# A change to a kernel

A Trainium2 kernel in Tile for eight cores. Each change is traced through the code before it is run; then its result is given, and at the end why.

## The inputs

From the reference program:

~~~python
kernel_name = 'mk_xattn_ffn_d1_seqx_r8_16c7c4'
~~~

The reference program's inputs, by name, type and shape, before any split over the cores:

~~~text
x: bfloat16 [4, 256, 256]
ctx_1024: bfloat16 [4, 256, 128]
L0_xattn_in_proj_w: bfloat16 [256, 128]
L0_xattn_conv_w: bfloat16 [256, 1, 4]
L0_xattn_conv_b: bfloat16 [256]
L0_xattn_x_proj_w: bfloat16 [40, 256]
L0_xattn_dt_proj_w: bfloat16 [256, 8]
L0_xattn_dt_proj_b: bfloat16 [256]
L0_xattn_A_log: bfloat16 [256, 16]
L0_xattn_D: bfloat16 [256]
L0_ffn_gate_w: bfloat16 [256, 16]
L0_ffn_expert_bias: bfloat16 [16]
L0_ffn_shared_gate_w: bfloat16 [256, 128]
L0_ffn_shared_up_w: bfloat16 [256, 128]
L0_ffn_shared_down_w: bfloat16 [128, 256]
L0_ffn_experts_gate_up: bfloat16 [16, 256, 256]
L0_ffn_experts_down: bfloat16 [16, 128, 256]
~~~

## The kernel

This version passes the check below.

~~~python
from concourse import bass, mybir
from concourse.libnrt import get_dma_mask_from_physical, PhysicalAddress, logical_to_physical_core_id
BF = mybir.dt.bfloat16
F32 = mybir.dt.float32
AF = mybir.ActivationFunctionType
OP = mybir.AluOpType
EN = mybir.EngineType
def input_shard_spec():
    b = ("core_a", "core_b")
    return {
        "x": (b, "hbm", None),
        "ctx_1024": (b, None, None),
        "L0_xattn_dt_proj_w": ("hbm", None),
        "L0_xattn_dt_proj_b": ("hbm",),
        "L0_xattn_A_log": ("hbm", None),
        "L0_xattn_D": ("hbm",),
    }
def _phys(rank_on_chip, arm):
    first = arm.logical - arm.logical % 8
    return logical_to_physical_core_id(first + rank_on_chip, arm.node_id_4 & 1, trn_type="TRN2")
def kernel(tc, ins, outs):
    nc = tc.nc
    out = outs[0]
    V, S, T, G = nc.vector, nc.scalar, nc.tensor, nc.gpsimd
    w = {k[3:]: v for k, v in ins.items() if k.startswith("L0_")}
    order = {EN.PE, EN.Activation, EN.DVE, EN.Pool, EN.SP}
    with (
        tc.sbuf_pool(name="sb", bufs=1) as P,
        tc.sbuf_pool(name="rot", bufs=3) as R,
        tc.psum_pool(name="psb", bufs=6) as PB,
        tc.psum_pool(name="psa", bufs=1) as PA,
        tc.manual_schedule(engines=order),
    ):
        def bank(shape, dtype=F32):
            return PB.tile(shape, dtype, name="bank", tag="b")
        idt = P.tile([128, 128], BF, name="idt")
        G.memset(idt[:], 1.0)
        G.affine_select(out=idt[:], in_=idt[:], compare_op=OP.is_equal, fill=0.0, base=0,
                        pattern=[[-1, 128]], channel_multiplier=1)
        X = P.tile([128, 2, 128], BF, name="X")
        GA = P.tile([128, 3, 256], BF, name="GA")
        GB = P.tile([128, 4, 256], BF, name="GB")
        junk = P.tile([128, 512], BF, name="junk")
        V.memset(junk[:], 0.0)
        V.memset(GA[:].bitcast(mybir.dt.uint32), 0)
        V.memset(GB[:].bitcast(mybir.dt.uint32), 0)
        xin = P.tile([128, 2, 260], BF, name="xin")
        V.memset(xin[:, :, 0:3], 0.0)
        dA = P.tile([128, 3, 2, 256], F32, name="dA")
        V.memset(dA[:, :, :, 0:1], 0.0)
        def dummy(n, width=512):
            t = bank([128, 512])
            for _ in range(n):
                T.matmul(t[:, 0:width], lhsT=junk[:, 0:128], rhs=junk[:, 0:width], start=True, stop=True)
        cw = P.tile([128, 2, 4], BF, name="cw")
        inp = P.tile([128, 2, 128], BF, name="inp")
        ctx = P.tile([128, 2, 128], BF, name="ctx")
        xp = P.tile([40, 256], BF, name="xp")
        x = P.tile([128, 256], BF, name="x")
        dtw = P.tile([128, 8], BF, name="dtw")
        cb = P.tile([128, 2], BF, name="cb")
        dtb = P.tile([128, 1], BF, name="dtb")
        alog = P.tile([16, 128], BF, name="alog")
        dsk = P.tile([128, 1], BF, name="dsk")
        gw = P.tile([128, 2, 16], BF, name="gw")
        eb = P.tile([128, 16], BF, name="eb")
        wgu = P.tile([128, 17, 2, 256], BF, name="wgu")
        wdn = P.tile([128, 17, 256], BF, name="wdn")
        nc.sync.dma_start(ctx[:], ins["ctx_1024"].rearrange("o (c p) m -> p (o c) m", p=128))
        S.dma_start(inp[:], w["xattn_in_proj_w"].rearrange("(c p) m -> p c m", p=128))
        S.preload_act_table_set("silu_and_others")
        nc.sync.dma_start(cw[:], w["xattn_conv_w"].rearrange("(c p) o k -> p c (o k)", p=128))
        nc.sync.dma_start(xp[:], w["xattn_x_proj_w"][:, :])
        nc.sync.dma_start(dtw[:], w["xattn_dt_proj_w"][:, :])
        nc.sync.dma_start(cb[:], w["xattn_conv_b"].rearrange("(c p) -> p c", p=128), allow_slow_non_contiguous=True)
        nc.sync.dma_start(x[:], ins["x"].rearrange("o p d -> p (o d)"))
        nc.sync.dma_start(dtb[:], w["xattn_dt_proj_b"].rearrange("(p o) -> p o", o=1))
        nc.sync.dma_start(alog[:], w["xattn_A_log"].rearrange("(g e) n -> g (e n)", e=8))
        nc.sync.dma_start(dsk[:], w["xattn_D"].rearrange("(p o) -> p o", o=1))
        nc.sync.dma_start(gw[:], w["ffn_gate_w"].rearrange("(c p) e -> p c e", p=128))
        nc.sync.dma_start(eb[:], w["ffn_expert_bias"][:].partition_broadcast(128))
        nc.sync.dma_start(wgu[:, 16, :, 0:128], w["ffn_shared_gate_w"].rearrange("(c p) j -> p c j", p=128))
        nc.sync.dma_start(wgu[:, 16, :, 128:256], w["ffn_shared_up_w"].rearrange("(c p) j -> p c j", p=128))
        for e in range(0, 16, 4):
            nc.sync.dma_start(wgu[:, e:e + 4], w["ffn_experts_gate_up"][e:e + 4].rearrange("e (c p) j -> p e c j", p=128))
        nc.sync.dma_start(wdn[:, 16], w["ffn_shared_down_w"][:, :])
        for e in range(0, 16, 8):
            nc.sync.dma_start(wdn[:, e:e + 8], w["ffn_experts_down"][e:e + 8].rearrange("e p d -> p e d"))
        with tc.collective(replica_groups=[list(range(8))], shared_outs=[X[:], GA[:], GB[:]], sems=3) as cc:
            s_x, s_a, s_b = cc.sems
            mh = P.tile([128, 1], F32, name="mh")
            G.memset(mh[:], -0.5)
            pid = V.partition_id()
            h = pid % 2
            dg = P.tile([128, 2, 4, 128], BF, name="dg")
            G.tensor_tensor(dg[:, 1], idt[:].unsqueeze(1).to_broadcast([128, 4, 128]),
                            cw[:, 1].unsqueeze(2).to_broadcast([128, 4, 128]), OP.mult)
            rep = P.tile([128, 16 * 8, 16], BF, name="rep")
            G.tensor_copy(rep[:], idt[:].unsqueeze(2).to_broadcast([128, 128, 16]))
            repf = rep[:].rearrange("p (g e) n -> p g (e n)", g=16)
            red = P.tile([128, 248], BF, name="red")
            G.memset(red[:], 1.0)
            G.affine_select(out=red[:], in_=red[:], compare_op=OP.is_ge, fill=0.0, base=16 * 120,
                            pattern=[[-16, 248]], channel_multiplier=1)
            G.affine_select(out=red[:], in_=red[:], compare_op=OP.is_ge, fill=0.0, base=-16 * 120 + 15,
                            pattern=[[16, 248]], channel_multiplier=-1)
            dD = P.tile([128, 128], BF, name="dD")
            G.tensor_tensor(dD[:], idt[:], dsk[:].to_broadcast([128, 128]), OP.mult)
            dummy(4)
            dummy(1, 128)
            psc = bank([128, 256], BF)
            for j in range(2):
                T.transpose(psc[:, j * 128:(j + 1) * 128], ctx[:, j], idt[:])
            dummy(1, 256)
            psi = bank([128, 256], BF)
            for j in range(2):
                T.transpose(psi[:, j * 128:(j + 1) * 128], inp[:, j], idt[:])
            cT = P.tile([128, 256], BF, name="cT")
            V.tensor_copy(cT[:], psc[:])
            iT = P.tile([128, 256], BF, name="iT")
            S.copy(iT[:], psi[:])
            cwf = P.tile([128, 4], F32, name="cwf")
            V.tensor_copy(cwf[:], cw[:, 0])
            for k in range(2):
                V.tensor_scalar(dg[:, 0, k], idt[:], cwf[:, k:k + 1], None, OP.mult)
            dummy(1)
            dummy(1, 128)
            pxi = []
            for c in range(2):
                pxi.append(bank([128, 256]))
                T.matmul(pxi[c][:], lhsT=iT[:, c * 128:(c + 1) * 128], rhs=cT[:], start=True, stop=True)
            S.copy(xin[:, 0, 3:259], pxi[0][:])
            for k in range(2, 4):
                V.tensor_scalar(dg[:, 0, k], idt[:], cwf[:, k:k + 1], None, OP.mult)
            V.tensor_copy(xin[:, 1, 3:259], pxi[1][:])
            pst = bank([128, 2, 48], BF)
            psd = bank([8, 128], BF)
            T.transpose(psd[:], dtw[:], idt[:])
            for j in range(2):
                T.transpose(pst[:, j, 0:40], xp[:, j * 128:(j + 1) * 128], idt[0:40, 0:40])
            psv = []
            for c in range(2):
                psv.append(bank([128, 256]))
                for k in range(4):
                    T.matmul(psv[c][:], lhsT=dg[:, c, k], rhs=xin[:, c, k:k + 256], start=(k == 0), stop=(k == 3))
                if c == 0:
                    dtT = P.tile([8, 128], BF, name="dtT")
                    V.tensor_copy(dtT[:], psd[:])
                    pxd = bank([128, 2, 128])
                    for j in range(2):
                        T.matmul(pxd[:, j], lhsT=xp[0:8, j * 128:(j + 1) * 128], rhs=dtT[:], start=True, stop=True)
            xBC = P.tile([128, 2, 2, 8, 16], BF, name="xBC")
            for c in range(2):
                V.tensor_copy(xBC[:, c, 0], pst[:, c, 8:24].unsqueeze(1).to_broadcast([128, 8, 16]))
            xdt = P.tile([128, 2, 128], BF, name="xdt")
            V.tensor_copy(xdt[:], pxd[:])
            for c in range(2):
                V.tensor_copy(xBC[:, c, 1], pst[:, c, 24:40].unsqueeze(1).to_broadcast([128, 8, 16]))
            st = P.tile([128, 6], F32, name="st")
            V.bn_stats(st[:], x[:])
            mv = P.tile([128, 2], F32, name="mv")
            V.bn_aggr(mv[:], st[:])
            zr = P.tile([128, 5], F32, name="zr")
            G.tensor_scalar(zr[:, 0:1], mv[:, 1:2], 1e-5, None, OP.add)
            G.tensor_tensor(zr[:, 1:2], zr[:, 0:1], mh[:], OP.pow)
            G.tensor_tensor(zr[:, 2:3], zr[:, 1:2], mv[:, 0:1], OP.mult)
            G.tensor_scalar(zr[:, 3:5], zr[:, 1:3], -1.0, None, OP.mult)
            u = P.tile([128, 2, 256], BF, name="u")
            for c in range(2):
                S.activation(u[:, c], psv[c][:], AF.Silu, bias=cb[:, c:c + 1])
            S.preload_act_table_set("natural_log_exp_and_others")
            psx = bank([128, 2, 128], BF)
            for c in range(2):
                T.transpose(psx[:, c], x[:, c * 128:(c + 1) * 128], idt[:])
            xT = P.tile([128, 2, 128], BF, name="xT")
            V.tensor_copy(xT[:], psx[:])
            psl = bank([128, 16], BF)
            T.transpose(psl[:], alog[:], idt[0:16, 0:16])
            psdt = bank([128, 256])
            for c in range(2):
                T.matmul(psdt[:], lhsT=xdt[:, c], rhs=u[:, c], start=(c == 0), stop=(c == 1))
            psBC = [bank([128, 256]) for _ in range(2)]
            for i in range(2):
                for c in range(2):
                    T.matmul(psBC[i][:], lhsT=xBC[:, c, i].rearrange("p e n -> p (e n)"), rhs=u[:, c],
                             start=(c == 0), stop=(c == 1))
            al = P.tile([128, 16], F32, name="al")
            V.tensor_copy(al[:], psl[:])
            uo = u[:, bass.ds(h, 1)].rearrange("p o l -> p (o l)")
            uown = P.tile([128, 256], BF, name="uown")
            V.tensor_copy(uown[:], uo)
            mn = P.tile([128, 256], F32, name="mn")
            V.tensor_scalar(mn[:], psdt[:], dtb[:], 40.0, OP.add, OP.min)
            vb = P.tile([128, 256], BF, name="vb")
            V.tensor_scalar(vb[:], psdt[:], dtb[:], None, OP.add)
            BC = P.tile([128, 2, 256], BF, name="BC")
            V.tensor_copy(BC[:, 0], psBC[0][:])
            V.tensor_copy(BC[:, 1], psBC[1][:])
            S.activation(mn[:], mn[:], AF.Exp)
            ea = P.tile([128, 16], F32, name="ea")
            S.activation(ea[:], al[:], AF.Exp)
            lnb = P.tile([128, 256], BF, name="lnb")
            S.activation(lnb[:], mn[:], AF.Ln, bias=1.0)
            nA = P.tile([128, 16], F32, name="nA")
            V.tensor_scalar(nA[:], ea[:], -1.0, None, OP.mult)
            dd = P.tile([128, 2, 256], BF, name="dd")
            V.tensor_tensor(dd[:, 0], vb[:], lnb[:], OP.max)
            V.tensor_tensor(dd[:, 1], dd[:, 0], uown[:], OP.mult)
            Md = P.tile([128, 2, 128], BF, name="Md")
            G.memset(Md[:, 1], -1.0 / 256.0)
            G.tensor_scalar(Md[:, 0], idt[:], -1.0 / 256.0, None, OP.add)
            onb = P.tile([128, 128], BF, name="onb")
            G.memset(onb[:], 1.0)
            gwh = P.tile([128, 2, 16], BF, name="gwh")
            G.tensor_scalar(gwh[:], gw[:], -0.5, None, OP.mult)
            ebf = P.tile([128, 16], F32, name="ebf")
            G.tensor_scalar(ebf[:], eb[:], 2.0, None, OP.mult)
            py = PA.tile([128, 256], F32, name="py", tag="acc")
            prs, scs, bus, sts = {}, {}, {}, {}
            def both(i):
                return BC[:, i].unsqueeze(1).to_broadcast([128, 2, 256])
            def do_rep(q):
                prs[q] = [bank([128, 2, 256]) for _ in range(2)]
                for i in range(2):
                    for j in range(2):
                        T.matmul(prs[q][i][:, j], lhsT=repf[:, 2 * q + j], rhs=dd[:, i], start=True, stop=True)
            def do_dur(q):
                dur = R.tile([128, 2, 256], BF, name="dur")
                S.copy(dur[:], prs[q][1][:])
                bus[q] = R.tile([128, 2, 256], BF, name="bu")
                G.tensor_tensor(bus[q][:], dur[:], both(0), OP.mult)
            def do_exp(q):
                for j in range(2):
                    S.activation(dA[:, q % 3, j, 1:256], prs[q][0][:, j, 1:256], AF.Exp,
                                 scale=nA[:, 2 * q + j:2 * q + j + 1])
            def do_scan(q):
                sts[q] = R.tile([128, 2, 256], BF, name="st_")
                V.tensor_tensor_scan(sts[q][:].rearrange("p j l -> p (j l)"),
                                     dA[:, q % 3].rearrange("p j l -> p (j l)"),
                                     bus[q][:].rearrange("p j l -> p (j l)"), 0.0, OP.mult, OP.add)
            on_pool = (5,)
            def do_c(q):
                scs[q] = R.tile([128, 2, 256], BF, name="sc_")
                (G if q in on_pool else V).tensor_tensor(scs[q][:], sts[q][:], both(1), OP.mult)
            def do_red(q):
                for j in range(2):
                    g = 2 * q + j
                    T.matmul(py[:], lhsT=red[:, 120 - 8 * g:248 - 8 * g], rhs=scs[q][:, j], start=False,
                             stop=(q == 7 and j == 1))
            do_rep(0)
            do_rep(1)
            do_exp(0)
            bus[0] = R.tile([128, 2, 256], BF, name="bu")
            V.tensor_tensor(bus[0][:], prs[0][1][:], both(0), OP.mult)
            T.matmul(py[:], lhsT=dD[:], rhs=uown[:], start=True, stop=False)
            do_dur(1)
            do_exp(1)
            do_rep(2)
            do_scan(0)
            do_c(0)
            dummy(1)
            pcm = PA.tile([128, 16], F32, name="pcm", tag="res")
            for c in range(2):
                T.matmul(pcm[:], lhsT=onb[:], rhs=gwh[:, c], start=(c == 0), stop=(c == 1))
            cm = P.tile([128, 16], F32, name="cm")
            zt = P.tile([128, 256], F32, name="zt")
            ze = P.tile([128, 256], F32, name="ze")
            sz = P.tile([128, 256], F32, name="sz")
            late = None
            for q in range(1, 8):
                if q + 1 < 8:
                    do_dur(q + 1)
                    do_exp(q + 1)
                if q == 3:
                    S.copy(cm[:], pcm[:])
                if q == 4:
                    S.activation(zt[:], x[:], AF.Identity, scale=zr[:, 1:2], bias=zr[:, 4:5])
                    S.activation(ze[:], x[:], AF.Exp, scale=zr[:, 3:4], bias=zr[:, 2:3])
                if q == 5:
                    S.activation(ze[:], ze[:], AF.Ln, bias=1.0)
                if q == 6:
                    S.activation(ze[:], ze[:], AF.Exp, scale=-1.0)
                    S.preload_act_table_set("silu_and_others")
                    G.tensor_tensor(sz[:], zt[:], ze[:], OP.mult)
                if q + 2 < 8:
                    do_rep(q + 2)
                if q < 4:
                    dummy(1)
                if q > 5:
                    dummy(2)
                do_scan(q)
                if q - 1 in on_pool:
                    do_c(q - 1)
                    late = q - 1
                    continue
                if q > 1:
                    do_c(q - 1)
                do_red(q - 1)
                if late is not None:
                    do_red(late)
                    late = None
            do_c(7)
            if late is not None:
                do_red(late)
            do_red(7)
            snd = P.tile([128, 128], BF, name="snd")
            oth = bass.ds((1 - h) * 128, 128)
            own = bass.ds(h * 128, 128)
            V.tensor_tensor(snd[:], py[:, oth], sz[:, oth], OP.mult)
            V.tensor_tensor(X[:, bass.ds(h, 1)].rearrange("p o l -> p (o l)"), py[:, own], sz[:, own], OP.mult)
            for arm in tc.SwitchCoreId([EN.Pool], n=512):
                me = arm.pa
                hh = me.phys & 1
                to = PhysicalAddress.from_phys(me.phys ^ 1)
                cc.remote_dma(X[:, hh], snd[:], remote_sem=s_x, pid=to.pnc, routing_id=to.rid,
                              dma_engine_mask=get_dma_mask_from_physical(me.phys, to.phys))
            px = bank([128, 2, 128])
            for c in range(2):
                for k in range(2):
                    T.matmul(px[:, c], lhsT=Md[:, c ^ k], rhs=xT[:, k], start=(c == 0 and k == 0), stop=False)
            pl = bank([128, 16])
            for k in range(2):
                T.matmul(pl[:], lhsT=xT[:, k], rhs=gwh[:, k], start=(k == 0), stop=False)
            x1 = PA.tile([128, 256], F32, name="x1", tag="res")
            T.matmul(x1[:], lhsT=idt[:], rhs=x[:], start=True, stop=False)
            dummy(3)
            cc.wait_inc(s_x, 16, acquire=[X[:]])
            for c in range(2):
                for k in range(2):
                    T.matmul(px[:, c], lhsT=Md[:, c ^ k], rhs=X[:, k], start=False, stop=(c == 1 and k == 1))
            for c in range(2):
                T.matmul(x1[:, c * 128:(c + 1) * 128], lhsT=X[:, c], rhs=idt[:], start=False, stop=(c == 1))
            for k in range(2):
                T.matmul(pl[:], lhsT=X[:, k], rhs=gwh[:, k], start=False, stop=(k == 1))
            xb = P.tile([128, 2, 128], BF, name="xb")
            S.copy(xb[:], px[:])
            st2 = P.tile([128, 6], F32, name="st2")
            V.bn_stats(st2[:], x1[:])
            mv2 = P.tile([128, 2], F32, name="mv2")
            V.bn_aggr(mv2[:], st2[:])
            r = P.tile([128, 2], F32, name="r")
            G.tensor_scalar(r[:, 0:1], mv2[:, 1:2], 1e-5, None, OP.add)
            G.tensor_tensor(r[:, 1:2], r[:, 0:1], mh[:], OP.pow)
            rr = r[:, 1:2]
            nl = P.tile([128, 16], F32, name="nl")
            V.scalar_tensor_tensor(nl[:], cm[:], mv2[:, 0:1], pl[:], OP.mult, OP.subtract)
            sg = P.tile([128, 16], F32, name="sg")
            S.activation(sg[:], nl[:], AF.Tanh, scale=rr)
            sel = P.tile([128, 16], F32, name="sel")
            m8 = P.tile([128, 8], F32, name="m8")
            cbu = P.tile([128, 16], F32, name="cbu")
            cs = P.tile([128, 1], F32, name="cs")
            cr = P.tile([128, 16], F32, name="cr")
            dgc = P.tile([128, 17, 128], BF, name="dgc")
            po = PA.tile([128, 256], F32, name="po", tag="acc")
            xs = P.tile([128, 256], F32, name="xs")
            units = [[e, e + 1] for e in range(0, 14, 2)] + [[14, 15], [16]]
            NU = len(units)
            pgs, sls, hss, hts = {}, {}, {}, {}
            def do_gu(i):
                es = units[i]
                n = len(es)
                pgs[i] = bank([128, 2, 256])
                for c in range(2):
                    T.matmul(pgs[i][:, 0:n], lhsT=xb[:, c], rhs=wgu[:, es[0]:es[0] + n, c],
                             start=(c == 0), stop=(c == 1))
            def do_silu(i):
                n = len(units[i])
                sls[i] = R.tile([128, 2, 128], BF, name="sl", bufs=5)
                S.activation(sls[i][:, 0:n], pgs[i][:, 0:n, 0:128], AF.Silu, scale=rr)
            def do_mul(i):
                n = len(units[i])
                hss[i] = R.tile([128, 2, 128], BF, name="hs", bufs=5)
                V.tensor_tensor(hss[i][:, 0:n], pgs[i][:, 0:n, 128:256], sls[i][:, 0:n], OP.mult)
            def do_tr(i):
                n = len(units[i])
                pt = bank([128, 2, 128])
                for k, e in enumerate(units[i]):
                    T.matmul(pt[:, k], lhsT=hss[i][:, k], rhs=dgc[:, e], start=True, stop=True)
                hts[i] = R.tile([128, 2, 128], BF, name="ht")
                if i == NU - 1:
                    V.tensor_copy(hts[i][:, 0:n], pt[:, 0:n])
                else:
                    S.copy(hts[i][:, 0:n], pt[:, 0:n])
            def do_down(i):
                for k, e in enumerate(units[i]):
                    T.matmul(po[:], lhsT=hts[i][:, k], rhs=wdn[:, e], start=(e == 0), stop=(e == 16))
            ahead = 5
            for i in range(ahead):
                do_gu(i)
                do_silu(i)
            V.tensor_tensor(sel[:], sg[:], ebf[:], OP.add)
            V.tensor_scalar(sg[:], sg[:], 0.5, 0.5, OP.mult, OP.add)
            V.max(m8[:], sel[:])
            V.scalar_tensor_tensor(cbu[:], sel[:], m8[:, 1:2], sg[:], OP.is_ge, OP.mult, accum_out=cs[:])
            do_mul(0)
            for e in range(6, 16, 2):
                G.tensor_tensor(dgc[:, e:e + 2], idt[:].unsqueeze(1).to_broadcast([128, 2, 128]),
                                cbu[:, e:e + 2].unsqueeze(2).to_broadcast([128, 2, 128]), OP.mult)
            for i in range(3):
                for e in units[i]:
                    V.tensor_scalar(dgc[:, e], idt[:], cbu[:, e:e + 1], None, OP.mult)
                do_mul(i + 1)
            V.tensor_scalar(cs[:], cs[:], 1e-20, None, OP.add)
            do_mul(4)
            V.tensor_scalar(dgc[:, 16], idt[:], cs[:], None, OP.mult)
            V.reciprocal(cr[:, 0:1], cs[:])
            V.tensor_tensor(cr[:, 1:2], cr[:, 0:1], rr, OP.mult)
            for i in range(NU + 2):
                if i < NU:
                    do_tr(i)
                if i == 0:
                    S.copy(xs[:], x1[:])
                if i + ahead < NU:
                    do_gu(i + ahead)
                    do_silu(i + ahead)
                    do_mul(i + ahead)
                if i >= 2:
                    do_down(i - 2)
            ob = P.tile([128, 256], BF, name="ob")
            V.scalar_tensor_tensor(ob[:], po[:], cr[:, 1:2], xs[:], OP.mult, OP.add)
            outv = out.rearrange("b (h p) d -> p (b h) d", p=128)
            for arm in tc.SwitchCoreId([EN.Pool], n=512):
                me, r_ = arm.pa, arm.logical % 8
                zero = _phys(0, arm)
                if r_:
                    to = PhysicalAddress.from_phys(zero)
                    cc.remote_dma(GA[:, r_ - 1] if r_ < 4 else GB[:, r_ - 4], ob[:],
                                  remote_sem=s_a if r_ < 4 else s_b, pid=to.pnc, routing_id=to.rid,
                                  dma_engine_mask=get_dma_mask_from_physical(me.phys, to.phys))
                else:
                    for rk, sem, buf in ((range(1, 4), s_a, GA), (range(4, 8), s_b, GB)):
                        total = sum(bin(get_dma_mask_from_physical(_phys(k, arm), me.phys)).count("1") for k in rk)
                        cc.wait_inc(sem, total, acquire=[buf[:]])
            S.dma_start(outv[:, 0], ob[:])
            S.dma_start(outv[:, 1:4], GA[:])
            nc.sync.dma_start(outv[:, 4:8], GB[:])
~~~

## The check

Each version is built for the chip and then run in the instruction-level simulator with its race detector on. The run must end, and the outputs must be finite and agree with the reference within bounds. A version can fail by a data race, a semaphore race, a deadlock, NaN or inf, wrong values, a read of memory that it has not written, or a refusal by the build. The simulator fills memory that was never written with NaN and refuses most reads of bytes that still belong to an earlier tile. Tile gives a tile its slot at its first write; tiles of one tag take their slots in the order in which the code first writes them, while other ready work may be reordered; a deadlock over slots is found when the kernel is built.

## Change 1, to the kernel above

~~~diff
--- before.py
+++ after.py
@@ -133,29 +133,15 @@
             for k in range(2, 4):
                 V.tensor_scalar(dg[:, 0, k], idt[:], cwf[:, k:k + 1], None, OP.mult)
             V.tensor_copy(xin[:, 1, 3:259], pxi[1][:])
-            pst = bank([128, 2, 48], BF)
             psd = bank([8, 128], BF)
             T.transpose(psd[:], dtw[:], idt[:])
-            for j in range(2):
-                T.transpose(pst[:, j, 0:40], xp[:, j * 128:(j + 1) * 128], idt[0:40, 0:40])
+            dtT = P.tile([8, 128], BF, name="dtT")
+            S.copy(dtT[:], psd[:])
             psv = []
             for c in range(2):
                 psv.append(bank([128, 256]))
                 for k in range(4):
                     T.matmul(psv[c][:], lhsT=dg[:, c, k], rhs=xin[:, c, k:k + 256], start=(k == 0), stop=(k == 3))
-                if c == 0:
-                    dtT = P.tile([8, 128], BF, name="dtT")
-                    V.tensor_copy(dtT[:], psd[:])
-                    pxd = bank([128, 2, 128])
-                    for j in range(2):
-                        T.matmul(pxd[:, j], lhsT=xp[0:8, j * 128:(j + 1) * 128], rhs=dtT[:], start=True, stop=True)
-            xBC = P.tile([128, 2, 2, 8, 16], BF, name="xBC")
-            for c in range(2):
-                V.tensor_copy(xBC[:, c, 0], pst[:, c, 8:24].unsqueeze(1).to_broadcast([128, 8, 16]))
-            xdt = P.tile([128, 2, 128], BF, name="xdt")
-            V.tensor_copy(xdt[:], pxd[:])
-            for c in range(2):
-                V.tensor_copy(xBC[:, c, 1], pst[:, c, 24:40].unsqueeze(1).to_broadcast([128, 8, 16]))
             st = P.tile([128, 6], F32, name="st")
             V.bn_stats(st[:], x[:])
             mv = P.tile([128, 2], F32, name="mv")
@@ -169,13 +155,19 @@
             for c in range(2):
                 S.activation(u[:, c], psv[c][:], AF.Silu, bias=cb[:, c:c + 1])
             S.preload_act_table_set("natural_log_exp_and_others")
-            psx = bank([128, 2, 128], BF)
-            for c in range(2):
-                T.transpose(psx[:, c], x[:, c * 128:(c + 1) * 128], idt[:])
-            xT = P.tile([128, 2, 128], BF, name="xT")
-            V.tensor_copy(xT[:], psx[:])
+            pxd = bank([128, 2, 128])
+            for j in range(2):
+                T.matmul(pxd[:, j], lhsT=xp[0:8, j * 128:(j + 1) * 128], rhs=dtT[:], start=True, stop=True)
+            pst = bank([128, 2, 48], BF)
+            for j in range(2):
+                T.transpose(pst[:, j, 0:40], xp[:, j * 128:(j + 1) * 128], idt[0:40, 0:40])
             psl = bank([128, 16], BF)
             T.transpose(psl[:], alog[:], idt[0:16, 0:16])
+            xdt = P.tile([128, 2, 128], BF, name="xdt")
+            V.tensor_copy(xdt[:], pxd[:])
+            xBC = P.tile([128, 2, 2, 8, 16], BF, name="xBC")
+            for c in range(2):
+                V.tensor_copy(xBC[:, c, 0], pst[:, c, 8:24].unsqueeze(1).to_broadcast([128, 8, 16]))
             psdt = bank([128, 256])
             for c in range(2):
                 T.matmul(psdt[:], lhsT=xdt[:, c], rhs=u[:, c], start=(c == 0), stop=(c == 1))
@@ -184,18 +176,22 @@
                 for c in range(2):
                     T.matmul(psBC[i][:], lhsT=xBC[:, c, i].rearrange("p e n -> p (e n)"), rhs=u[:, c],
                              start=(c == 0), stop=(c == 1))
+            psx = PA.tile([128, 2, 128], BF, name="psx", tag="res")
+            for c in range(2):
+                T.transpose(psx[:, c], x[:, c * 128:(c + 1) * 128], idt[:])
+            mn = P.tile([128, 256], F32, name="mn")
+            V.tensor_scalar(mn[:], psdt[:], dtb[:], 40.0, OP.add, OP.min)
             al = P.tile([128, 16], F32, name="al")
             V.tensor_copy(al[:], psl[:])
+            vb = P.tile([128, 256], BF, name="vb")
+            V.tensor_scalar(vb[:], psdt[:], dtb[:], None, OP.add)
+            for c in range(2):
+                V.tensor_copy(xBC[:, c, 1], pst[:, c, 24:40].unsqueeze(1).to_broadcast([128, 8, 16]))
             uo = u[:, bass.ds(h, 1)].rearrange("p o l -> p (o l)")
             uown = P.tile([128, 256], BF, name="uown")
             V.tensor_copy(uown[:], uo)
-            mn = P.tile([128, 256], F32, name="mn")
-            V.tensor_scalar(mn[:], psdt[:], dtb[:], 40.0, OP.add, OP.min)
-            vb = P.tile([128, 256], BF, name="vb")
-            V.tensor_scalar(vb[:], psdt[:], dtb[:], None, OP.add)
             BC = P.tile([128, 2, 256], BF, name="BC")
             V.tensor_copy(BC[:, 0], psBC[0][:])
-            V.tensor_copy(BC[:, 1], psBC[1][:])
             S.activation(mn[:], mn[:], AF.Exp)
             ea = P.tile([128, 16], F32, name="ea")
             S.activation(ea[:], al[:], AF.Exp)
@@ -206,6 +202,7 @@
             dd = P.tile([128, 2, 256], BF, name="dd")
             V.tensor_tensor(dd[:, 0], vb[:], lnb[:], OP.max)
             V.tensor_tensor(dd[:, 1], dd[:, 0], uown[:], OP.mult)
+            V.tensor_copy(BC[:, 1], psBC[1][:])
             Md = P.tile([128, 2, 128], BF, name="Md")
             G.memset(Md[:, 1], -1.0 / 256.0)
             G.tensor_scalar(Md[:, 0], idt[:], -1.0 / 256.0, None, OP.add)
@@ -227,7 +224,7 @@
             def do_dur(q):
                 dur = R.tile([128, 2, 256], BF, name="dur")
                 S.copy(dur[:], prs[q][1][:])
-                bus[q] = R.tile([128, 2, 256], BF, name="bu")
+                bus[q] = R.tile([128, 2, 256], BF, name="bu", bufs=4)
                 G.tensor_tensor(bus[q][:], dur[:], both(0), OP.mult)
             def do_exp(q):
                 for j in range(2):
@@ -250,18 +247,17 @@
             do_rep(0)
             do_rep(1)
             do_exp(0)
-            bus[0] = R.tile([128, 2, 256], BF, name="bu")
+            bus[0] = R.tile([128, 2, 256], BF, name="bu", bufs=4)
             V.tensor_tensor(bus[0][:], prs[0][1][:], both(0), OP.mult)
             T.matmul(py[:], lhsT=dD[:], rhs=uown[:], start=True, stop=False)
             do_dur(1)
             do_exp(1)
             do_rep(2)
+            do_dur(2)
             do_scan(0)
             do_c(0)
-            dummy(1)
-            pcm = PA.tile([128, 16], F32, name="pcm", tag="res")
-            for c in range(2):
-                T.matmul(pcm[:], lhsT=onb[:], rhs=gwh[:, c], start=(c == 0), stop=(c == 1))
+            do_rep(3)
+            xT = P.tile([128, 2, 128], BF, name="xT")
             cm = P.tile([128, 16], F32, name="cm")
             zt = P.tile([128, 256], F32, name="zt")
             ze = P.tile([128, 256], F32, name="ze")
@@ -269,9 +265,15 @@
             late = None
             for q in range(1, 8):
                 if q + 1 < 8:
-                    do_dur(q + 1)
                     do_exp(q + 1)
+                if q + 2 < 8:
+                    do_dur(q + 2)
                 if q == 3:
+                    S.copy(xT[:], psx[:])
+                    pcm = PA.tile([128, 16], F32, name="pcm", tag="res")
+                    for c in range(2):
+                        T.matmul(pcm[:], lhsT=onb[:], rhs=gwh[:, c], start=(c == 0), stop=(c == 1))
+                if q == 4:
                     S.copy(cm[:], pcm[:])
                 if q == 4:
                     S.activation(zt[:], x[:], AF.Identity, scale=zr[:, 1:2], bias=zr[:, 4:5])
@@ -282,11 +284,9 @@
                     S.activation(ze[:], ze[:], AF.Exp, scale=-1.0)
                     S.preload_act_table_set("silu_and_others")
                     G.tensor_tensor(sz[:], zt[:], ze[:], OP.mult)
-                if q + 2 < 8:
-                    do_rep(q + 2)
-                if q < 4:
-                    dummy(1)
-                if q > 5:
+                if q + 3 < 8:
+                    do_rep(q + 3)
+                if q > 4:
                     dummy(2)
                 do_scan(q)
                 if q - 1 in on_pool:
@@ -314,10 +314,10 @@
                 to = PhysicalAddress.from_phys(me.phys ^ 1)
                 cc.remote_dma(X[:, hh], snd[:], remote_sem=s_x, pid=to.pnc, routing_id=to.rid,
                               dma_engine_mask=get_dma_mask_from_physical(me.phys, to.phys))
-            px = bank([128, 2, 128])
+            px = [bank([128, 128]) for _ in range(2)]
             for c in range(2):
                 for k in range(2):
-                    T.matmul(px[:, c], lhsT=Md[:, c ^ k], rhs=xT[:, k], start=(c == 0 and k == 0), stop=False)
+                    T.matmul(px[c][:], lhsT=Md[:, c ^ k], rhs=xT[:, k], start=(k == 0), stop=False)
             pl = bank([128, 16])
             for k in range(2):
                 T.matmul(pl[:], lhsT=xT[:, k], rhs=gwh[:, k], start=(k == 0), stop=False)
@@ -327,13 +327,14 @@
             cc.wait_inc(s_x, 16, acquire=[X[:]])
             for c in range(2):
                 for k in range(2):
-                    T.matmul(px[:, c], lhsT=Md[:, c ^ k], rhs=X[:, k], start=False, stop=(c == 1 and k == 1))
+                    T.matmul(px[c][:], lhsT=Md[:, c ^ k], rhs=X[:, k], start=False, stop=(k == 1))
             for c in range(2):
                 T.matmul(x1[:, c * 128:(c + 1) * 128], lhsT=X[:, c], rhs=idt[:], start=False, stop=(c == 1))
             for k in range(2):
                 T.matmul(pl[:], lhsT=X[:, k], rhs=gwh[:, k], start=False, stop=(k == 1))
             xb = P.tile([128, 2, 128], BF, name="xb")
-            S.copy(xb[:], px[:])
+            V.tensor_copy(xb[:, 0], px[0][:])
+            S.copy(xb[:, 1], px[1][:])
             st2 = P.tile([128, 6], F32, name="st2")
             V.bn_stats(st2[:], x1[:])
             mv2 = P.tile([128, 2], F32, name="mv2")
~~~

### Trace

1. The diff, hunk by hunk.
 - Conv hunk: `pst` leaves this place, `dtT` is now copied by `S`, and the writes of `pxd`, `xBC` and `xdt` move out.
 - Projection hunk: `pxd`, `pst`, `psl` now come in that order on tag "b"; `xdt` and `xBC[:, c, 0]` follow; `psx` leaves.
 - psBC hunk: `psx` becomes a PA tile on tag "res"; `mn` and `vb` move up; the copy into `xBC[:, c, 1]` stands after the `psBC` loop.
 - `V.tensor_copy(BC[:, 1], psBC[1][:])` moves behind `dd`.
 - "bu" has `bufs=4` at both calls.
 - `do_dur` and `do_rep` run one trip earlier; `pcm` and `cm` move to trips 3 and 4; `xT` is copied by `S` at trip 3; dummies change.
 - `px` becomes two banks; `xb` is filled half by `V`, half by `S`.

2. `dtT`: does `S.copy(dtT[:], psd[:])` have a written source? `T.transpose(psd[:], dtw[:], idt[:])` precedes it, and `dtT` is read only by the later `pxd` matmuls. ScalarE may read PSUM in any dtype, by the Trainium skill's PSUM page. Closed.

3. `xBC` needs its writers and readers listed per half, in program order.
 - Half 0 is written by `V.tensor_copy(xBC[:, c, 0], pst[:, c, 8:24]...)` for c = 0, 1, before `psdt`.
 - The header of the psBC loop lies in two unchanged lines between hunks: `psBC = [bank([128, 256]) for _ in range(2)]` and `for i in range(2):`. Old lines 182-183 map to new lines 174-175, so both values of i still run there.
 - The matmul is `T.matmul(psBC[i][:], lhsT=xBC[:, c, i].rearrange("p e n -> p (e n)"), rhs=u[:, c], ...)`. At i = 0 it reads half 0, which is written. At i = 1 it reads `xBC[:, 0, 1]` and then `xBC[:, 1, 1]`.
 - Half 1 is written by `V.tensor_copy(xBC[:, c, 1], pst[:, c, 24:40]...)`, which now follows `psx`, `mn`, `al` and `vb`.

4. Could scheduling put that write ahead of the read? Dependencies are taken from the traced accesses in order. A read traced before a write gives a write-after-read edge, so VectorE's copy is held until the i = 1 matmuls have read. The order is therefore fixed the wrong way round, rather than merely possible.

5. Is there any earlier writer of those bytes? `xBC` is allocated once as `P.tile([128, 2, 2, 8, 16], BF, name="xBC")` from the `bufs=1` pool, with its own tag. No memset covers it; the memsets at the top cover `junk`, `GA`, `GB`, part of `xin` and part of `dA`. The slot is taken at the half-0 write, and 2 × 128 bf16 elements per partition stay unwritten when TensorE loads them as weights. This is a read of memory that was never written. If execution went on, `psBC[1]` would be NaN, then `BC[:, 1]`, `scs` and `py`.

6. Would the build stop sooner on the tag "b" ring of 6? Numbering the first writes: six dummies and transposes (1-6), dummy 7, `pxi` 8-9, `psd` 10, `psv` 11-12, `pxd` 13, `pst` 14, `psl` 15, `psdt` 16, `psBC` 17-18, reps from 19.
 - `psdt` 16 needs `psd` released, which is `S.copy(dtT...)` before the Silu calls. `psBC` 17 and 18 need both Silus, which precede nothing that waits on `psBC`.
 - `prs[0][1]` is 20 and needs a free bank; should it take that of `pst` 14, the last reader there is the half-1 copy on VectorE. That copy waits only for matmuls already ahead of it on TensorE and `mn`, `al`, `vb` ahead of it on VectorE. No cycle.
 - `prs[2][1]` is 24 and needs `psBC[1]`, read by the moved `BC[:, 1]` copy behind `dd`. `dd` waits on ScalarE's Ln, not on rep 2. No cycle.

7. Main loop. Rep q+3 needs the banks of rep q. At q = 1, rep 4 needs `do_exp(1)` and `do_dur(1)`, both issued before the loop. At q = 4, rep 7 needs exp 4 and dur 4, issued in trips 3 and 2. Dummies 35, 36, 37 at q = 5, 6, 7 can take banks of `prs[5]` and `prs[6]`, all read by then.

8. "bu" with four slots: `do_dur(q + 2)` needs the slot of `bus[q - 2]`, read by `do_scan(q - 2)` one or more trips earlier. `dA[:, q % 3]` keeps its distance: exp q+1 follows scan q-2. All eight dur calls occur: 1 and 2 before the loop, 3 to 7 at q = 1 to 5, and 0 through `bus[0]`.

9. Tag "res" has one slot with writers `psx`, `pcm`, `x1` in that order. `S.copy(xT[:], psx[:])` at q = 3 frees `psx` for `pcm`; `S.copy(cm[:], pcm[:])` at q = 4 frees it for `x1`. PA holds two banks beside PB's six, which is eight.

10. `px` on banks 38 and 39 has `start=(k == 0)` in each, so each group clears its own bank. VectorE and ScalarE then read different banks, so no bank conflict arises. Should gu tiles take the banks of `px[0]`, `px[1]` or `pl`, the readers of these do not depend on gu. Closed.

11. Weighing: the rings, tags and new engine operands hold up. The half-1 copy of `xBC` lands behind its only readers, and this holds on every schedule. The forecast is a refused or flagged read of unwritten `xBC[:, c, 1]`; NaN downstream would be the consequence and not the first event.

Verdict before the run: it reads memory that it has not written, or goes out of bounds (chance of passing: 3 in 100).

### Result

The version read memory that it had not written, or went out of bounds.

~~~text
concourse.bass_interp.WorkerFailure: Worker process crashed during simulation: 1 (exit code 1), 2 (exit code 1), 3 (exit code 1), 4 (exit code 1), 5 (exit code 1), 6 (exit code 1), 7 (exit code 1), 8 (exit code 1)
Worker 1 raised RuntimeError: Attempt to read data for sbuf tensor xBC_247 (id: 41) accessed memory that's uninitialized
(The other workers' errors are in this exception's `raised`, and on stderr.)
~~~

## Trying a fix

Step 5 of the trace found this fault. The message's `xBC_247` is the tile `xBC`: the i = 1 matmuls load `xBC[:, c, 1]`, and its copies from `pst[:, c, 24:40]` stand after that loop. A repair must put both copies before the i = 1 matmuls, here before `psBC`; `pst` is already written there.

~~~diff
--- before.py
+++ after.py
@@ -172,4 +172,6 @@
             for c in range(2):
                 T.matmul(psdt[:], lhsT=xdt[:, c], rhs=u[:, c], start=(c == 0), stop=(c == 1))
+            for c in range(2):
+                V.tensor_copy(xBC[:, c, 1], pst[:, c, 24:40].unsqueeze(1).to_broadcast([128, 8, 16]))
             psBC = [bank([128, 256]) for _ in range(2)]
             for i in range(2):
@@ -186,6 +188,4 @@
             vb = P.tile([128, 256], BF, name="vb")
             V.tensor_scalar(vb[:], psdt[:], dtb[:], None, OP.add)
-            for c in range(2):
-                V.tensor_copy(xBC[:, c, 1], pst[:, c, 24:40].unsqueeze(1).to_broadcast([128, 8, 16]))
             uo = u[:, bass.ds(h, 1)].rearrange("p o l -> p (o l)")
             uown = P.tile([128, 256], BF, name="uown")
~~~

Both halves of `xBC` are now written before any matmul reads them, and the read waits for the copies. No tile is added, and `pst` is released earlier. The copies wait on nothing behind them on VectorE. The remaining risk is a second fault in the moved reps, the four "bu" slots or tag "res", hidden so far; a recount shows each reused slot's readers issued before its next writer. Chance of passing: 93 in 100.

The patched version passed the check.

The run confirms that with both half-1 copies ahead of `psBC` no unwritten byte is read and no second fault shows; it was not run on a chip. The patch cures the fault. It gives up the change's late place for those copies: `mn` and `vb` now stand behind them on VectorE. By the code's order, moving the `psBC` loop below the late copies, and ahead of the `BC[:, 0]` copy, should also mend it (not run). The other hunks were not tested one by one.

## Why change 1 failed

The rule comes from the check as stated: a version can fail by a read of memory that it has not written, and the read by these i = 1 matmuls is refused. A read traced before the write is held ahead of it on every schedule. Before the change both half-1 copies stood ahead of the `psdt` and `psBC` matmuls, which protected the read. By the code's order a chip would load leftover SBUF bytes as the weights for `psBC[1]`, hence wrong `BC[:, 1]` (not run).

The trace in hindsight. The forecast was right; steps 3 to 5 decided it. Step 5's list of top memsets ("cover `junk`, `GA`, `GB`, part of `xin` and part of `dA`") leaves out `G.memset(idt[:], 1.0)`. Step 6: the Silus "precede nothing that waits on `psBC`" is false: `V.tensor_copy(BC[:, 0], psBC[0][:])` comes after them; what holds is that the Silus need nothing from `psBC`. Step 8: "All eight dur calls" is false: `do_dur` runs seven times, 1 to 7, and `bus[0]` is made directly by `V.tensor_tensor`. The bank numbers, 1 to 39, recount correctly. The pass of the patched version, which keeps the rotation, the "res" tag and the split `px`, settles those doubts as far as the check goes.

To carry over. When copies that fill parts of one tile are moved separately, list for each part its writer and its first reader in program order; a loop over the parts that stays whole may read a part whose copy has moved below it.
